# A change to a kernel

A Trainium2 kernel in raw Bass. Each change is traced through the code before it is run; then its result is given, and at the end why.

## The inputs

From the reference program:

~~~python
kernel_name = 'mk_seq_postln_d1_jaxref_r8_9f8425'
~~~

The reference program's inputs, by name, type and shape:

~~~text
L0_attn_hidden_states: float32 [8, 512, 128]
L0_attn_Wq: float32 [128, 512]
L0_attn_Wk: float32 [128, 64]
L0_attn_Wv: float32 [128, 64]
L0_attn_Wo: float32 [256, 128]
L0_ffn_wqkv: float32 [2, 128, 1536]
L0_ffn_q_scale: float32 [2, 64]
L0_ffn_k_scale: float32 [2, 64]
L0_ffn_wo: float32 [2, 512, 128]
L0_ffn_ln_g: float32 [2, 128]
L0_ffn_ln_b: float32 [2, 128]
L0_ffn_w1: float32 [2, 128, 682]
L0_ffn_b1: float32 [2, 682]
L0_ffn_w2: float32 [2, 341, 128]
L0_ffn_b2: float32 [2, 128]
~~~

## The kernel

This version passes the check below. Parts that the changes do not touch are left out, as marked.

~~~python
from collections import namedtuple
from contextlib import ExitStack
import concourse.bass as bass
from concourse import mybir
ALU = mybir.AluOpType
ACT = mybir.ActivationFunctionType
F32 = mybir.dt.float32
F32R = mybir.dt.float32r
BF16 = mybir.dt.bfloat16
I32 = mybir.dt.int32
AX_X = mybir.AxisListType.X
P = 128
B, S, C = 8, 512, 128
TT = S // P
LN_EPS = 1e-5
H, KV, D = 8, 2, 32
G = H // KV
NQK = (H + KV) * D
# ... lines 19 to 22 left out
LAYERS, LH, LD, W = 2, 8, 64, 64
INNER = LH * LD
PAIRS = LH // 2
# ... lines 26 to 33 left out
    def __init__(self, sem, per, lead=1, unit=1):
        self.sem, self.per, self.lead, self.unit = sem, per, lead, unit
    def at(self, n, k):
        return n * (self.per * self.unit) + (self.lead * self.per + k) * self.unit
    def past(self, n, k, back=1):
        return n * (self.per * self.unit) + ((self.lead - back) * self.per + k) * self.unit
class TileSignal(Signal):
    def tile(self, n, t, k):
        return self.at(n, t * (self.per // TT) + k)
class Chain:
    def __init__(self, engine, sig, n, passed=None):
        self.engine, self.sig, self.n, self.count, self.passed = engine, sig, n, 0, passed
# ... lines 46 to 60 left out
def global_attention(nc, io, sems, memory, xtok, xs, ident):
    def sb(name, shape, dt=F32):
        return memory.enter_context(nc.sbuf_tensor(name, shape, dt))
# ... lines 64 to 68 left out
    ps = memory.enter_context(nc.psum_tensor("ps_a", [P, 8, 512], F32))
# ... lines 70 to 105 left out
    rden = sb("a_rden", [P, S])
# ... lines 107 to 180 left out
    def gpsimd(pool, following_part, early):
# ... lines 182 to 196 left out
        def gated(n, g):
# ... lines 198 to 201 left out
            pool.tensor_tensor(og[:, g, :], outs[:], rden[:], ALU.mult).then_inc(og_ready.sem, 1)
# ... lines 203 to 559 left out
    def vector(dve, following_part):
# ... lines 561 to 569 left out
        def rotate(n, p, split):
            dve.wait_ge(head_read.sem, head_read.at(n, PIECE["qkv", TT - 1] + 1))
            heads = qkv[p][:, :, 0:NQK].rearrange("p t (h d) -> p t h d", d=D)
            cos = rope[:, :, 0:1, :].to_broadcast([P, TT, NH, RD])
            sin = rope[:, :, 1:2, :].to_broadcast([P, TT, NH, RD])
            hr = RD // 2
            split.add(dve.tensor_tensor(rot[:, 0], heads[:, :, :, 0:RD], cos, ALU.mult))
            split.add(dve.tensor_tensor(rot[:, 1, :, :, 0:hr], heads[:, :, :, hr:RD], sin[:, :, :, 0:hr], ALU.mult))
            split(dve.tensor_tensor(rot[:, 1, :, :, hr:RD], heads[:, :, :, 0:hr], sin[:, :, :, hr:RD], ALU.mult))
            split.add(dve.tensor_tensor(heads[:, :, :, 0:RD], rot[:, 0], rot[:, 1], ALU.add))
# ... lines 580 to 584 left out
        def low_parts(n, p, split):
            heads = qkv[p][:, :, 0:NQK].rearrange("p t (h d) -> p t h d", d=D)
            split.settle()
            split.add(dve.tensor_tensor(q3[:, :, H:NH, D:2 * D].bitcast(F32R), heads[:, :, H:NH, :],
                                        q3[:, :, H:NH, 0:D], ALU.subtract))
            split.add(dve.tensor_tensor(q3[:, :, 0:H, 2 * D:].bitcast(F32R), heads[:, :, 0:H, :],
                                        q3[:, :, 0:H, 0:D], ALU.subtract))
        def silu(n, p, g, bank):
            dve.wait_ge(head_read.sem, head_read.at(n, PIECE["gate", g] + 1))
            dve.wait_ge(rden_link.sem, rden_link.past(n, 3 * g + 3, 2))
            dve.scalar_tensor_tensor(out=gate[p][:, g, :], in0=tanh[:], scalar=1.0,
                                     in1=ps[:, bank, :], op0=ALU.add, op1=ALU.mult).then_inc(gate_ready.sem, 1)
        def reciprocals(n, chain, g, half, ready=2):
            cols = slice(half * S // 2, (half + 1) * S // 2)
            if half == 0:
                dve.wait_ge(outs_ready.sem, outs_ready.at(n, 2 * g + ready))
                dve.wait_ge(og_ready.sem, og_ready.at(n, g))
            chain.add(dve.reciprocal(rden[:, cols], dens[:, cols]))
        def gates(n, p, chain, g):
            chain.settle()
            chain.add(dve.scalar_tensor_tensor(out=rden[:], in0=rden[:], scalar=0.5, in1=gate[p][:, g, :],
                                               op0=ALU.mult, op1=ALU.mult))
# ... lines 607 to 618 left out
        def normalise(n, norm):
            dve.wait_ge(rstd_link.sem, rstd_link.at(n, 2))
            for t in range(TT):
                norm.add(dve.tensor_scalar(y[:, t, :], y[:, t, :], mv[:, t, 0:1], rstd[:, 1, t:t + 1],
                                           ALU.subtract, ALU.mult))
            norm.settle_apart()
        def batch(n, p, cur, nxt, prev):
# ... lines 626 to 635 left out
            if prev:
                reciprocals(n - 1, rden_chain, 0, 0)
            M(2, 0)
            M(2, 1)
            if prev:
                reciprocals(n - 1, rden_chain, 0, 1)
# ... lines 642 to 656 left out
            if prev:
                reciprocals(n - 1, rden_chain, 1, 0)
                reciprocals(n - 1, rden_chain, 1, 1)
                gates(n - 1, 1 - p, rden_chain, 1)
            M(6, 0)
            M(6, 1)
            if prev:
                residual(n - 1, norm, BANK_OF["projected"])
                statistics(norm)
            if nxt:
                silu(n + 1, 1 - p, 1, BANK_OF["gate", 1])
            M(7, 0)
            if prev:
                normalise(n - 1, norm)
            M(7, 1)
            if prev:
                norm.add(dve.tensor_copy(xtok[:, bass.ds((n - 1) * TT, TT), :], y[:]))
        def head(n, p):
            split = Chain(dve, split_link, n, passed)
            rotate(n, p, split)
            high_parts(n, p, split)
            low_parts(n, p, split)
            for g in range(KV):
                silu(n, p, g, FIRST_BANKS[PIECE["gate", g] % len(FIRST_BANKS)])
        def drain(n, p):
            rden_chain = Chain(dve, rden_link, n, passed)
            norm = Chain(dve, norm_link, n, passed)
            for half in range(2):
                reciprocals(n, rden_chain, 0, half, 1)
            gates(n, p, rden_chain, 0)
            advance(following_part)
            advance(following_part)
            for half in range(2):
                reciprocals(n, rden_chain, 1, half)
            gates(n, p, rden_chain, 1)
            advance(following_part)
            residual(n, norm, HEAD_BANK)
            statistics(norm)
            advance(following_part)
            normalise(n, norm)
            norm.add(dve.tensor_copy(xtok[:, bass.ds(n * TT, TT), :], y[:]))
            for _ in following_part:
                pass
        over_batches(dve, head, batch, drain)
    return Programs(sync, gpsimd, tensor, scalar, vector, {"scores_read": (max_ready.sem, max_ready.at(B - 1, 2 * H)),
                                                           "g0_weighted": (pv_done.sem, pv_done.at(B - 1, TT)),
                                                           "weighted": (pv_done.sem, pv_done.at(B - 1, KV * TT))})
def windowed_ffn(nc, io, sems, memory, early, xtok, xs, ident, last):
    def sb(name, shape, dt=F32):
        return memory.enter_context(nc.sbuf_tensor(name, shape, dt))
    signals = []
    def signal(name, per, lead=1, unit=1):
        s = Signal(sems.enter_context(nc.semaphore(name)), per, lead, unit)
        signals.append(s)
        return s
    def tiled(name, each, unit=1):
        s = TileSignal(sems.enter_context(nc.semaphore(name)), TT * each, 2, unit)
        signals.append(s)
        return s
    ps = memory.enter_context(nc.psum_tensor("ps_b", [P, 8, 512], F32))
    QK_BANK, S_BANK, O_BANK = 0, 2, 4
    BANK = {"k": 5, "out": 5, "p0": 6, "v": 6, "p1": 7, "q": 7}
    H_LAG, QK_LAG, V_LAG, Q_LAG, K_LAG, S_LAG, P_LAG, PV_LAG, OUT_LAG = 0, 0, 0, 1, 2, 2, (4, 3), 4, 5
    SUM_LAG, ROT_LAG, QADD_LAG, KADD_LAG, POW_LAG, MIX_LAG = 1, 0, 1, 2, 2, 2
    MAX_LAG, EXP_LAG, DIV_LAG = 2, 2, 3
    wqkv, wo, qs, xpos, tab, mask, maskb, identb, mhalf = early
    hT = sb("b_hT", [P, TT, P])
    sq = sb("b_sq", [P, 2, 2 * INNER])
    ss = sb("b_ss", [P, TT, 2 * LH])
    rn = sb("b_rn", [P, TT, 2 * LH])
    rc = sb("b_rc", [P, 2, 2, INNER])
    rs = sb("b_rs", [P, 2, 2, INNER])
    qk = sb("b_qk", [P, 2, 2, INNER])
    v = sb("b_v", [P, TT, LH, LD])
    vmix = sb("b_vmix", [P, TT, LH, LD])
    qT = sb("b_qT", [P, 2, PAIRS, P])
    KROW = 960
    kT = sb("b_kT", [P, PAIRS, KROW])
    nmax = sb("b_nmax", [P, 2, LH])
    bias = sb("b_bias", [P, 2, LH])
# ... lines 737 to 743 stand in the diff
    cols = sb("c_cols", [P, NCOLS])
    hn = sb("c_hn", [P, TT, C])
    hg = sb("c_hg", [P, 2, S])
    gelu = sb("c_gelu", [P, HT, S])
    mid = sb("c_mid", [P, HT, S])
    stats = sb("c_stats", [P, TT, 6])
    mv = sb("c_mv", [P, TT, 2])
    rstd = sb("c_rstd", [P, 2, TT])
    fstats = sb("f_stats", [P, TT, 6])
    fmv = sb("f_mv", [P, 2, TT, 2])
    frstd = sb("f_rstd", [P, 2, 3, TT])
    BW, CW = 4, 4
    consts_in = sems.enter_context(nc.semaphore("b_consts_in"))
    consts_set = sems.enter_context(nc.semaphore("b_consts_set"))
    mhalf_set = sems.enter_context(nc.semaphore("b_mhalf_set"))
    consts_cast = sems.enter_context(nc.semaphore("b_consts_cast"))
    passed = sems.enter_context(nc.semaphore("b_passed"))
    bw_loaded = signal("bw_loaded", BW, unit=16)
    cw_loaded = signal("cw_loaded", CW, unit=16)
    tab_ready = signal("tab_ready", 6)
    h_ready = tiled("b_h_ready", 1)
    qk_done = tiled("b_qk_done", 1)
    v_done = tiled("b_v_done", 1)
    sq_ready = tiled("b_sq_ready", 1)
    ss_ready = tiled("b_ss_ready", 1)
    rn_link = tiled("b_rn_link", 2)
    rot_ready = tiled("b_rot_ready", 3)
    q_ready = tiled("b_q_ready", 1)
    k_link = tiled("b_k_link", 2)
    v_ready = tiled("b_v_ready", 1)
    vmix_ready = tiled("b_vmix_ready", 2, unit=16)
    q_turned = tiled("b_q_turned", 1)
    k_turned = tiled("b_k_turned", 1)
    qT_ready = tiled("b_qT_ready", 1)
    kT_ready = tiled("b_kT_ready", 1)
    s_done = tiled("b_s_done", 1)
    max_ready = tiled("b_max_ready", 1)
    bias_ready = tiled("b_bias_ready", 1)
    exp_ready = [tiled(f"b_exp_ready{r}", PAIRS) for r in range(2)]
    rden_ready = tiled("b_rden_ready", 1)
    p_ready = [tiled(f"b_p_ready{r}", 1) for r in range(2)]
    p_turned = [tiled(f"b_p_turned{r}", 1) for r in range(2)]
    pT_ready = [tiled(f"b_pT_ready{r}", 1) for r in range(2)]
    pv_done = tiled("b_pv_done", 1)
    oT_ready = tiled("b_oT_ready", 1)
    wo_done = tiled("b_wo_done", 1)
    x_added = tiled("b_x_added", 2)
    h_turned = signal("c_h_turned", 1)
    ln_link = signal("c_ln_link", 3 * TT)
    ln_rstd = signal("c_ln_rstd", 2)
    hn_turned = signal("c_hn_turned", 1)
    hg_ready = signal("c_hg_ready", 1, lead=2)
    up_done = signal("c_up_done", 2 * HT)
    gelu_ready = signal("c_gelu_ready", HT)
    mid_ready = signal("c_mid_ready", HT)
    down_done = signal("c_down_done", 1)
    x_out = signal("c_x_out", 2, lead=B)
    f_turned = signal("f_turned", 1)
    f_link = signal("f_link", 2 + 2 * TT)
    f_rstd = signal("f_rstd_ready", 4, lead=2)
    f_normed = signal("f_normed", TT, lead=2)
    f_stored = signal("f_stored", 1, unit=16)
    def over_tiles(engine, l, step, between=lambda i: None):
        for i in range(2 * TT):
            step(l * B + i // TT, i // TT, i % TT, lambda lag, i=i: lag <= i)
            between(i)
            if l == 0:
                yield
        with engine.Fori(0, B - 2) as m:
            for t in range(TT):
                step(m + (l * B + 2), m + 2, t, lambda lag: True)
        for i in range(OUT_LAG):
            step(l * B + (B + i // TT), B + i // TT, i % TT, lambda lag, i=i: lag > i)
            between(i - OUT_LAG)
    def back(n, t, lag):
        return n + (t - lag) // TT, (t - lag) % TT
    FIRST_TURN, FIRST_RESULT, SECOND_TURN = 1 - OUT_LAG, 2 - OUT_LAG, 3 - OUT_LAG
    TURN_BANK, NORM_BANK, UP_BANK, OUT_BANKS, DOWN_BANK = 0, 1, 2, (6, 1), 7
    def up_bank(n, i, a):
        return UP_BANK + 2 * ((n * HT + i) % 2) + a
    def up_before(n, i):
        return (n * HT + i - 2) // HT, (n * HT + i - 2) % HT
    def load_attention(sp, l):
        sp.dma_start(wqkv[:], io["wqkv"][l]).then_inc(bw_loaded.sem, 16)
        sp.dma_start(wo[:], io["lwo"][l].rearrange("(a p) c -> p a c", p=P)).then_inc(bw_loaded.sem, 16)
        sp.dma_start(qs[:, 0, :], io["qs"][l:l + 1, :].to_broadcast([P, LD])).then_inc(bw_loaded.sem, 16)
        sp.dma_start(qs[:, 1, :], io["ks"][l:l + 1, :].to_broadcast([P, LD])).then_inc(bw_loaded.sem, 16)
# ... lines 831 to 869 left out
    def prepare(pool):
        pool.memset(mhalf[:], -0.5).then_inc(mhalf_set, 1)
        pool.wait_ge(consts_in, 32)
        for i in range(2):
            for c in range(2):
                pool.tensor_copy(maskb[:, i, c], mask[:, i, c:c + 1, :].to_broadcast([P, PAIRS, P])).then_inc(consts_cast, 1)
        pool.tensor_copy(identb[:], ident[:]).then_inc(consts_cast, 1)
        tables(pool, 0)
    def tables(pool, l):
# ... lines 879 to 881 left out
        for j in range(2):
            s = qs[:, j:j + 1, :].to_broadcast([P, TT, LD])
            pool.tensor_tensor(tab[:, :, j, 0, :], xpos[:, :, j, 0, :], s, ALU.mult).then_inc(tab_ready.sem, 1)
            pool.tensor_tensor(tab[:, :, j, 1, 0:hd], xpos[:, :, j, 1, 0:hd], s[:, :, hd:LD], ALU.mult).then_inc(tab_ready.sem, 1)
            pool.tensor_tensor(tab[:, :, j, 1, hd:LD], xpos[:, :, j, 1, hd:LD], s[:, :, 0:hd], ALU.mult).then_inc(tab_ready.sem, 1)
    def gpsimd(pool):
# ... lines 888 to 897 left out
        def clamp(n, t):
            pool.wait_ge(ss_ready.sem, ss_ready.tile(n, t, 1))
            for r in range(2):
                pool.wait_ge(exp_ready[r].sem, exp_ready[r].tile(n, t - TT, PAIRS))
# ... lines 902 to 917 left out
        def scale_keys(n, t):
            x = qk[:, t % 2, 1, :].rearrange("p (h d) -> p h d", d=LD)
            nrm = rn[:, t, LH:].rearrange("p (h o) -> p h o", o=1).to_broadcast([P, LH, LD])
            pool.wait_ge(rn_link.sem, rn_link.tile(n, t, 2))
            pool.wait_ge(k_link.sem, k_link.tile(n, t, 1))
            pool.tensor_tensor(x, x, nrm, ALU.mult).then_inc(k_link.sem, 1)
        def step(n, b, t, there):
            if there(KADD_LAG):
                add_keys(*back(n, t, KADD_LAG))
            if there(POW_LAG):
                clamp(*back(n, t, POW_LAG))
            if there(H_LAG):
                copy_h(n, b, t)
            if there(POW_LAG):
                norms(*back(n, t, POW_LAG))
            if there(KADD_LAG):
                scale_keys(*back(n, t, KADD_LAG))
            if there(QADD_LAG):
                add_queries(*back(n, t, QADD_LAG))
        def scales(n):
            pool.wait_ge(ln_link.sem, ln_link.at(n, 2 * TT))
            pool.tensor_scalar(rstd[:, 0, :], mv[:, :, 1], LN_EPS, None, ALU.add).then_inc(ln_rstd.sem, 1)
            pool.wait_ge(ln_rstd.sem, ln_rstd.at(n, 1))
            pool.tensor_tensor(rstd[:, 1, :], rstd[:, 0, :], mhalf[:, 0:TT], ALU.pow).then_inc(ln_rstd.sem, 1)
        def final_scales(n):
            r, m = frstd[:, n % 2], fmv[:, n % 2]
            pool.wait_ge(f_link.sem, f_link.at(n, 2 + 2 * TT))
            pool.wait_ge(f_normed.sem, f_normed.at(n - 2, TT))
            pool.sem_inc(passed, 1)
            pool.tensor_scalar(r[:, 0, :], m[:, :, 1], LN_EPS, None, ALU.add).then_inc(f_rstd.sem, 1)
            pool.tensor_scalar(r[:, 2, :], m[:, :, 0], -1.0, None, ALU.mult).then_inc(f_rstd.sem, 1)
            pool.wait_ge(f_rstd.sem, f_rstd.at(n, 1))
            pool.tensor_tensor(r[:, 1, :], r[:, 0, :], mhalf[:, 0:TT], ALU.pow).then_inc(f_rstd.sem, 1)
            pool.wait_ge(f_rstd.sem, f_rstd.at(n, 3))
            pool.tensor_tensor(r[:, 2, :], r[:, 2, :], r[:, 1, :], ALU.mult).then_inc(f_rstd.sem, 1)
        def between(l, i):
            if l == 0 and i == 0:
                clear()
        pool.wait_ge(mhalf_set, 1)
        pool.wait_ge(*last["scores_read"])
        for l in range(LAYERS):
            yield from over_tiles(pool, l, step, lambda i, l=l: between(l, i))
            for b in range(B):
                scales(l * B + b)
                if b == 1 and l < LAYERS - 1:
                    tables(pool, l + 1)
                if l == LAYERS - 1 and b >= 3:
                    final_scales(b - 3)
            if l == LAYERS - 1:
                for b in range(B - 3, B):
                    final_scales(b)
    def tensor(pe):
        pe.wait_ge(consts_cast, 5)
        def x_bank(name):
            return ps[:, BANK[name], :]
        def project_qk(n, t):
            pe.wait_ge(h_ready.sem, h_ready.tile(n, t, 1))
            pe.wait_ge(rot_ready.sem, rot_ready.tile(n, t - 1, 3))
            for j in range(2):
                last = pe.matmul(ps[:, QK_BANK + j, :], hT[:, t, :], wqkv[:, j * INNER:(j + 1) * INNER],
                                 start=True, stop=True)
            last.then_inc(qk_done.sem, 1)
        def project_v(n, t, there):
            if there(P_LAG[0]):
                pe.wait_ge(pT_ready[0].sem, pT_ready[0].tile(n, t + V_LAG - P_LAG[0], 1))
            else:
                pe.wait_ge(v_ready.sem, v_ready.tile(n, t - 1, 1))
            pe.wait_ge(h_ready.sem, h_ready.tile(n, t, 1))
            pe.matmul(x_bank("v"), hT[:, t, :], wqkv[:, 2 * INNER:], start=True, stop=True).then_inc(v_done.sem, 1)
        def turn_q(n, t, there):
            if there(P_LAG[1]):
                pe.wait_ge(pT_ready[1].sem, pT_ready[1].tile(n, t + Q_LAG - P_LAG[1], 1))
            else:
                pe.wait_ge(qT_ready.sem, qT_ready.tile(n, t - 1, 1))
            pe.wait_ge(q_ready.sem, q_ready.tile(n, t, 1))
            for a in range(PAIRS):
                last = pe.transpose(x_bank("q")[:, a * P:(a + 1) * P], qk[:, t % 2, 0, a * P:(a + 1) * P], ident[:])
            last.then_inc(q_turned.sem, 1)
        def turn_k(n, t, there):
            if there(OUT_LAG + 1):
# ... lines 998 to 1003 stand in the diff
            last.then_inc(k_turned.sem, 1)
        def scores(n, t):
            pe.wait_ge(qT_ready.sem, qT_ready.tile(n, t, 1))
            pe.wait_ge(kT_ready.sem, kT_ready.tile(n, t, 1))
            for r in range(2):
                pe.wait_ge(exp_ready[r].sem, exp_ready[r].tile(n, t - 1, PAIRS))
            pe.sem_inc(passed, 1)
            for c in range(2):
                for r in range(2):
                    rows = slice(LD * r, LD * r + LD)
                    pe.matmul(ps[W * c:W * c + W, S_BANK + r, :], identb[rows, rows],
                              maskb[rows, 0 if t == 0 else 1, c].rearrange("p a s -> p (a s)"), start=True, stop=False)
            even, odd = t * W, TT * W + t * W
            before = TT * W + (t - 1) % TT * W
            for a in range(PAIRS):
                for c, other in ((0, before), (1, odd)):
                    for r in range(2):
                        rows = slice(LD * r, LD * r + LD)
                        k = kT[rows, a, even:even + 2 * (other - even)].rearrange("p (x y) -> p x y", x=2)[:, :, 0:W]
                        out = ps[W * c:W * c + W, S_BANK + r, a * P:(a + 1) * P].rearrange("p (x y) -> p x y", x=2)
                        last = pe.matmul(out, qT[rows, t % 2, a, W * c:W * c + W], k, start=False, stop=a == PAIRS - 1)
            last.then_inc(s_done.sem, 1)
        def turn_probs(n, t, r, there):
            if r == 0:
                if there(V_LAG + 1):
                    pe.wait_ge(v_ready.sem, v_ready.tile(n, t + P_LAG[0] - V_LAG - 1, 1))
                else:
                    pe.wait_ge(pT_ready[0].sem, pT_ready[0].tile(n, t - 1, 1))
            else:
                if there(Q_LAG + 1):
                    pe.wait_ge(qT_ready.sem, qT_ready.tile(n, t + P_LAG[1] - Q_LAG - 1, 1))
                else:
                    pe.wait_ge(pT_ready[1].sem, pT_ready[1].tile(n, t - 1, 1))
            pe.wait_ge(p_ready[r].sem, p_ready[r].tile(n, t, 1))
            for a in range(PAIRS):
                last = pe.transpose(x_bank(f"p{r}")[:, a * P:(a + 1) * P], probs[:, t % 2, r * PAIRS + a, :], ident[:])
            last.then_inc(p_turned[r].sem, 1)
        def weighted(n, t):
            for r in range(2):
                pe.wait_ge(pT_ready[r].sem, pT_ready[r].tile(n, t, 1))
            pe.wait_ge(vmix_ready.sem, vmix_ready.tile(n, t, 2))
            pe.wait_ge(oT_ready.sem, oT_ready.tile(n, t - 1, 1))
            for a in range(PAIRS):
                for c, values in ((0, vmix), (1, v)):
                    for r in range(2):
                        last = pe.matmul(ps[LD * r:LD * r + LD, O_BANK, a * P + W * c:a * P + W * c + W],
                                         values[:, t, 2 * a + r, :], pT[:, t % 2, r, a, W * c:W * c + W],
                                         start=True, stop=True)
            last.then_inc(pv_done.sem, 1)
        def out_project(n, t, there):
            if there(K_LAG):
# ... lines 1055 to 1060 stand in the diff
            last.then_inc(wo_done.sem, 1)
        def step(n, b, t, there):
            if there(K_LAG):
                turn_k(*back(n, t, K_LAG), there)
            if there(QK_LAG):
                project_qk(*back(n, t, QK_LAG))
            if there(S_LAG):
                scores(*back(n, t, S_LAG))
            for r in range(2):
                if there(P_LAG[r]):
                    turn_probs(*back(n, t, P_LAG[r]), r, there)
            if there(OUT_LAG):
                out_project(*back(n, t, OUT_LAG), there)
            if there(V_LAG):
                project_v(*back(n, t, V_LAG), there)
            if there(Q_LAG):
                turn_q(*back(n, t, Q_LAG), there)
            if there(PV_LAG):
                weighted(*back(n, t, PV_LAG))
        def turn_h(n, b):
            if b == 0:
                pe.wait_ge(rot_ready.sem, rot_ready.at(n + B - 1, 3 * TT))
            pe.wait_ge(x_added.sem, x_added.at(n, 2 * TT))
            pe.wait_ge(ln_link.sem, ln_link.past(n, 3 * TT))
            pe.sem_inc(passed, 1)
            for t in range(TT):
                last = pe.transpose(ps[:, TURN_BANK, t * P:(t + 1) * P], xs[:, b, t * P:(t + 1) * P], ident[:])
            last.then_inc(h_turned.sem, 1)
        def turn_hn(n, b, final):
            if final and b >= 3:
                pe.wait_ge(f_link.sem, f_link.at(b - 3, 2))
            pe.wait_ge(ln_link.sem, ln_link.at(n, 3 * TT))
            pe.wait_ge(hg_ready.sem, hg_ready.at(n - 1, 1))
            pe.sem_inc(passed, 1)
            for t in range(TT):
                last = pe.transpose(ps[:, NORM_BANK, t * P:(t + 1) * P], hn[:, t, :], ident[:])
            last.then_inc(hn_turned.sem, 1)
        def up(n, b, i):
            m = HSIZE[i]
            pe.wait_ge(hg_ready.sem, hg_ready.at(n, 1))
            if b == 0 and i == 1:
                pe.wait_ge(x_added.sem, x_added.at(n + B - 1, 2 * TT))
            k, j = up_before(n, i)
            if k >= 0:
                pe.wait_ge(mid_ready.sem, mid_ready.at(k, j + 1))
            pe.sem_inc(passed, 1)
            for a in (1, 0):
                pe.matmul(ps[0:m, up_bank(n, i, a), :], w1[:, a * HID + i * P:a * HID + i * P + m], hg[:, n % 2],
                          start=True, stop=True).then_inc(up_done.sem, 1)
        def down(n, i):
            m = HSIZE[i]
            pe.wait_ge(mid_ready.sem, mid_ready.at(n, i + 1))
            if i == 0:
                pe.wait_ge(x_out.sem, x_out.at(n - 1, 2))
                pe.sem_inc(passed, 1)
            last = pe.matmul(ps[:, DOWN_BANK, :], w2[0:m, i, :], mid[0:m, i, :], start=(i == 0), stop=(i == HT - 1))
            if i == HT - 1:
                last.then_inc(down_done.sem, 1)
        def turn_out(n, b):
            pe.wait_ge(x_out.sem, x_out.at(n, 2))
            pe.wait_ge(f_link.sem, f_link.at(b - 1, 2))
            pe.wait_ge(hg_ready.sem, hg_ready.at(min(n + 2, LAYERS * B - 1), 1))
            pe.sem_inc(passed, 1)
            for t in range(TT):
                for r in range(2):
                    half = slice(64 * r, 64 * r + 64)
                    last = pe.transpose(ps[:, OUT_BANKS[r], 64 * t:64 * t + 64],
                                        xs[half, b, r + t * P:r + (t + 1) * P], ident[half, half])
            last.then_inc(f_turned.sem, 1)
        def ffn(n, b, final):
            up(n, b, 0)
            if b > 0:
                down(n - 1, 1)
            up(n, b, 1)
            if b > 0:
                down(n - 1, 2)
            if b + 1 < B:
                turn_hn(n + 1, b + 1, final)
            if b + 2 < B:
                turn_h(n + 2, b + 2)
# ... lines 1141 to 1168 left out
    def scalar(act):
# ... lines 1170 to 1174 left out
        def keep_v(n, t):
            act.wait_ge(v_done.sem, v_done.tile(n, t, 1))
            act.wait_ge(pv_done.sem, pv_done.tile(n, t - TT, 1))
            act.copy(v[:, t].rearrange("p h d -> p (h d)"), ps[:, BANK["v"], :]).then_inc(v_ready.sem, 1)
        def keep_qT(n, t):
            act.wait_ge(q_turned.sem, q_turned.tile(n, t, 1))
            act.wait_ge(s_done.sem, s_done.tile(n, t - 2, 1))
            act.copy(qT[:, t % 2].rearrange("p a q -> p (a q)"), ps[:, BANK["q"], :]).then_inc(qT_ready.sem, 1)
        def keep_kT(n, t):
# ... lines 1184 to 1186 left out
            act.copy(out, ps[:, BANK["k"], :].rearrange("p (a e d) -> p a e d", e=2, d=W)).then_inc(kT_ready.sem, 1)
        def exponentials(n, t, r):
            act.wait_ge(bias_ready.sem, bias_ready.tile(n, t, 1))
            act.wait_ge(p_turned[r].sem, p_turned[r].tile(n, t - 2, 1))
            for a in range(PAIRS):
                e, h = r * PAIRS + a, 2 * a + r
                act.activation(probs[:, t % 2, e, :], ps[:, S_BANK + r, a * P:(a + 1) * P], ACT.Exp,
                               scale=rn[:, t, h:h + 1], bias=bias[:, t % 2, e:e + 1],
                               accum_out=den[:, t % 2, e:e + 1]).then_inc(exp_ready[r].sem, 1)
        def keep_pT(n, t, r):
            act.wait_ge(p_turned[r].sem, p_turned[r].tile(n, t, 1))
            act.wait_ge(pv_done.sem, pv_done.tile(n, t - 2, 1))
            act.copy(pT[:, t % 2, r].rearrange("p a q -> p (a q)"), ps[:, BANK[f"p{r}"], :]).then_inc(pT_ready[r].sem, 1)
# ... lines 1200 to 1203 left out
        def step(n, b, t, there):
            if there(K_LAG):
                keep_kT(*back(n, t, K_LAG))
            if there(Q_LAG + 1):
                keep_qT(*back(n, t, Q_LAG + 1))
            if there(V_LAG + 1):
                keep_v(*back(n, t, V_LAG + 1))
            if there(QK_LAG):
                squares(*back(n, t, QK_LAG))
            if there(PV_LAG + 1):
                keep_oT(*back(n, t, PV_LAG + 1))
            for r in range(2):
                if there(P_LAG[r]):
                    keep_pT(*back(n, t, P_LAG[r]), r)
            if there(EXP_LAG):
                exponentials(*back(n, t, EXP_LAG), 1)
                exponentials(*back(n, t, EXP_LAG), 0)
        def scale_h(n):
            act.wait_ge(hn_turned.sem, hn_turned.at(n, 1))
            act.wait_ge(up_done.sem, up_done.past(n - 1, 2 * HT))
            act.activation(hg[:, n % 2], ps[:, NORM_BANK, :], ACT.Identity, scale=cols[:, LNG:LNG + 1],
                           bias=cols[:, LNB:LNB + 1]).then_inc(hg_ready.sem, 1)
        def gelus(n, i):
            m = HSIZE[i]
            act.wait_ge(up_done.sem, up_done.at(n, 2 * i + 1))
            act.wait_ge(mid_ready.sem, mid_ready.past(n, i + 1))
            act.activation(gelu[0:m, i, :], ps[0:m, up_bank(n, i, 1), :], ACT.Gelu,
                           bias=cols[0:m, B1G + i:B1G + i + 1]).then_inc(gelu_ready.sem, 1)
        def normalise(b):
            act.wait_ge(f_rstd.sem, f_rstd.at(b, 4))
            for t in range(TT):
                x = xtok[:, b * TT + t, :]
                act.activation(x, x, ACT.Identity, scale=frstd[:, b % 2, 1, t:t + 1],
                               bias=frstd[:, b % 2, 2, t:t + 1]).then_inc(f_normed.sem, 1)
        def ffn(n, b, final):
            gelus(n, 0)
            gelus(n, 1)
            if b + 1 < B:
                scale_h(n + 1)
            gelus(n, 2)
            if final and b >= 3:
                normalise(b - 3)
        for l in range(LAYERS):
            n0 = l * B
            yield from over_tiles(act, l, step)
            act.wait_ge(cw_loaded.sem, cw_loaded.at(l, CW))
            scale_h(n0)
            for b in range(B):
                ffn(n0 + b, b, l == LAYERS - 1)
        for b in range(B - 3, B):
            normalise(b)
    def vector(dve):
        def linker(sig, n):
            return Chain(dve, sig, n, passed)
        def rotate(n, t, *parts):
            p, hd = t % 2, LD // 2
            x, c, s = (z.rearrange("p j (h d) -> p j h d", d=LD)
                       for z in (ps[:, QK_BANK:QK_BANK + 2, :], rc[:, p], rs[:, p]))
            cos = tab[:, t, :, 0:1, :].to_broadcast([P, 2, LH, LD])
            sin = tab[:, t, :, 1:2, :].to_broadcast([P, 2, LH, LD])
            dve.wait_ge(sq_ready.sem, sq_ready.tile(n, t, 1))
            dve.wait_ge(k_link.sem, k_link.tile(n, t - 2, 1))
            for part in parts:
                if part == "low":
                    dve.tensor_tensor(s[:, :, :, 0:hd], x[:, :, :, hd:LD], sin[:, :, :, 0:hd], ALU.mult).then_inc(rot_ready.sem, 1)
                elif part == "high":
                    dve.tensor_tensor(s[:, :, :, hd:LD], x[:, :, :, 0:hd], sin[:, :, :, hd:LD], ALU.mult).then_inc(rot_ready.sem, 1)
                else:
                    dve.tensor_tensor(c, x, cos, ALU.mult).then_inc(rot_ready.sem, 1)
        def square_sums(n, t):
            dve.wait_ge(sq_ready.sem, sq_ready.tile(n, t, 1))
            dve.wait_ge(rn_link.sem, rn_link.tile(n, t - TT, 2))
            dve.tensor_reduce(ss[:, t, :], sq[:, t % 2, :].rearrange("p (h d) -> p h d", d=LD), AX_X,
                              ALU.add).then_inc(ss_ready.sem, 1)
        def maxima(n, t):
            dve.wait_ge(s_done.sem, s_done.tile(n, t, 1))
            dve.tensor_reduce(nmax[:, t % 2, :], ps[:, S_BANK:S_BANK + 2, :].rearrange("p r (a s) -> p (r a) s", s=P), AX_X,
                              ALU.max, negate=True).then_inc(max_ready.sem, 1)
        def biases(n, t):
            dve.wait_ge(max_ready.sem, max_ready.tile(n, t, 1))
            dve.wait_ge(rn_link.sem, rn_link.tile(n, t, 2))
            for r in range(2):
                dve.wait_ge(exp_ready[r].sem, exp_ready[r].tile(n, t - 2, PAIRS))
# ... lines 1287 to 1301 stand in the diff
            for r in range(2):
                x = xs[64 * r:64 * r + 64, b, r + t * P:r + (t + 1) * P]
                dve.tensor_tensor(x, ps[64 * r:64 * r + 64, BANK["out"], 0:P], x, ALU.add).then_inc(x_added.sem, 1)
        def step(n, b, t, there):
# ... lines 1306 to 1312 stand in the diff
                maxima(*back(n, t, MAX_LAG))
            if there(ROT_LAG):
                rotate(*back(n, t, ROT_LAG), "low")
            if there(MAX_LAG):
                biases(*back(n, t, MAX_LAG))
            if there(OUT_LAG):
                on, ot = back(n, t, OUT_LAG)
                add_x(on, b + (t - OUT_LAG) // TT, ot)
            if there(ROT_LAG):
                rotate(*back(n, t, ROT_LAG), "whole", "high")
        def statistics(n):
            link = linker(ln_link, n)
            dve.wait_ge(h_turned.sem, h_turned.at(n, 1))
            dve.wait_ge(ln_rstd.sem, ln_rstd.past(n, 2))
            for t in range(TT):
                link.add(dve.bn_stats(stats[:, t, :], ps[:, TURN_BANK, t * C:(t + 1) * C]))
            link.settle_apart()
            for t in range(TT):
                link.add(dve.bn_aggr(mv[:, t, :], stats[:, t, :]))
        def normalise(n):
            dve.wait_ge(ln_rstd.sem, ln_rstd.at(n, 2))
            dve.wait_ge(hn_turned.sem, hn_turned.past(n, 1))
            dve.sem_inc(passed, 1)
            for t in range(TT):
                dve.tensor_scalar(hn[:, t, :], ps[:, TURN_BANK, t * C:(t + 1) * C], mv[:, t, 0:1], rstd[:, 1, t:t + 1],
                                  ALU.subtract, ALU.mult).then_inc(ln_link.sem, 1)
        def gated(n, i):
            m = HSIZE[i]
            dve.wait_ge(gelu_ready.sem, gelu_ready.at(n, i + 1))
            dve.wait_ge(up_done.sem, up_done.at(n, 2 * i + 2))
            dve.wait_ge(down_done.sem, down_done.past(n, 1))
            dve.scalar_tensor_tensor(out=mid[0:m, i, :], in0=ps[0:m, up_bank(n, i, 0), :], scalar=cols[0:m, B1A + i:B1A + i + 1],
                                     in1=gelu[0:m, i, :], op0=ALU.add, op1=ALU.mult).then_inc(mid_ready.sem, 1)
        def put_x(n, b):
            dve.wait_ge(down_done.sem, down_done.at(n, 1))
            dve.wait_ge(h_turned.sem, h_turned.at(n, 1))
            for r in range(2):
                rows = slice(64 * r, 64 * r + 64)
                x = xs[rows, b, r:r + S]
                dve.scalar_tensor_tensor(out=x, in0=ps[rows, DOWN_BANK, :], scalar=cols[rows, B2:B2 + 1], in1=x,
                                         op0=ALU.add, op1=ALU.add).then_inc(x_out.sem, 1)
        def final_statistics(b):
            link = linker(f_link, b)
            x = xtok[:, b * TT:(b + 1) * TT, :]
            dve.wait_ge(f_turned.sem, f_turned.at(b, 1))
            for r in range(2):
                half = x[:, :, 64 * r:64 * r + 64]
                link.add(dve.tensor_tensor(half, ps[:, OUT_BANKS[r], 0:S // 2].rearrange("p (t c) -> p t c", c=64), half, ALU.add))
            link.settle()
            for t in range(TT):
                link.add(dve.bn_stats(fstats[:, t, :], x[:, t, :]))
            link.settle_apart()
            dve.wait_ge(f_rstd.sem, f_rstd.at(b - 2, 4))
            for t in range(TT):
                link.add(dve.bn_aggr(fmv[:, b % 2, t, :], fstats[:, t, :]))
        def ffn(n, b, final):
            if b + 1 < B:
                normalise(n + 1)
            gated(n, 0)
            gated(n, 1)
            if b > 0:
                put_x(n - 1, b - 1)
            if b + 2 < B:
                statistics(n + 2)
            gated(n, 2)
            if final and b > 0:
                final_statistics(b - 1)
        for l in range(LAYERS):
            n0 = l * B
            def between(i):
                if i == FIRST_TURN:
                    statistics(n0)
                if i == FIRST_RESULT:
                    normalise(n0)
                if i == SECOND_TURN:
                    statistics(n0 + 1)
            dve.wait_ge(tab_ready.sem, tab_ready.at(l, 6))
            dve.sem_inc(passed, 1)
            yield from over_tiles(dve, l, step, between)
            for b in range(B):
# ... lines 1393 to 1396 left out
def build(nc, io):
    with ExitStack() as ctx, ExitStack() as sems:
        def sb(name, shape, dt=F32):
            return ctx.enter_context(nc.sbuf_tensor(name, shape, dt))
# ... lines 1401 to 1403 left out
        early = [sb("b_wqkv", [P, 3 * INNER]), sb("b_wo", [P, PAIRS, C]), sb("b_qs", [P, 2, LD]),
                 sb("b_xpos", [P, TT, 2, 2, LD]), sb("b_tab", [P, TT, 2, 2, LD]), sb("b_mask", [P, 2, 2, P]),
                 sb("b_maskb", [P, 2, 2, PAIRS, P], BF16), sb("b_identb", [P, P], BF16), sb("b_mhalf", [P, 2 * LH])]
# ... lines 1407 to 1479 left out
~~~

## The check

Each version is built for the chip and then run in the instruction-level simulator with its race detector on. The run must end, and the outputs must be finite and agree with the reference within bounds. A version can fail by a data race, a semaphore race, a deadlock, NaN or inf, wrong values, a read of memory that it has not written, or a refusal by the build. The simulator fills memory that was never written with NaN and refuses most reads of bytes that still belong to an earlier tile.

## Change 1, to the kernel above

~~~diff
--- before.py
+++ after.py
@@ -737,7 +737,7 @@
     probs = sb("b_probs", [P, 2, LH, P])
     pT = sb("b_pT", [P, 2, 2, PAIRS, P])
     den = sb("b_den", [P, 2, LH])
-    rden = sb("b_rden", [P, 2, LH, 1])
+    rden = ps[:, BANK["k"], P:P + LH].rearrange("p (h o) -> p h o", o=1)
     oT = sb("b_oT", [P, 2, PAIRS, P])
     w1 = sb("c_w1", [P, 2 * HID])
     w2 = sb("c_w2", [P, HT, C])
@@ -998,6 +998,9 @@
                 pe.wait_ge(x_added.sem, x_added.tile(n, t + K_LAG - OUT_LAG - 1, 2))
             else:
                 pe.wait_ge(kT_ready.sem, kT_ready.tile(n, t - 1, 1))
+            if there(DIV_LAG + 1) and not there(OUT_LAG + 1):
+                for r in range(2):
+                    pe.wait_ge(p_ready[r].sem, p_ready[r].tile(n, t + K_LAG - DIV_LAG - 1, 1))
             pe.wait_ge(k_link.sem, k_link.tile(n, t, 2))
             for a in range(PAIRS):
                 last = pe.transpose(x_bank("k")[:, a * P:(a + 1) * P], qk[:, t % 2, 1, a * P:(a + 1) * P], ident[:])
@@ -1055,6 +1058,9 @@
                 pe.wait_ge(kT_ready.sem, kT_ready.tile(n, t + OUT_LAG - K_LAG, 1))
             else:
                 pe.wait_ge(x_added.sem, x_added.tile(n, t - 1, 2))
+            if there(DIV_LAG):
+                for r in range(2):
+                    pe.wait_ge(p_ready[r].sem, p_ready[r].tile(n, t + OUT_LAG - DIV_LAG, 1))
             pe.wait_ge(oT_ready.sem, oT_ready.tile(n, t, 1))
             for a in range(PAIRS):
                 last = pe.matmul(x_bank("out")[:, 0:P], wo[:, a, :], oT[:, t % 2, a, :], start=(a == 0), stop=(a == PAIRS - 1))
@@ -1287,15 +1293,17 @@
             split = lambda z: z.rearrange("p (r a) -> p r a", a=PAIRS)
             dve.tensor_tensor(split(bias[:, t % 2, :]), split(nmax[:, t % 2, :]),
                               rn[:, t, 0:LH].rearrange("p (a r) -> p r a", r=2), ALU.mult).then_inc(bias_ready.sem, 1)
-        def reciprocals(n, t):
+        def reciprocals(n, t, there):
+            if there(K_LAG):
+                dve.wait_ge(kT_ready.sem, kT_ready.tile(n, t + DIV_LAG - K_LAG, 1))
             for r in range(2):
                 dve.wait_ge(exp_ready[r].sem, exp_ready[r].tile(n, t, PAIRS))
-            dve.reciprocal(rden[:, t % 2, :, 0], den[:, t % 2, :]).then_inc(rden_ready.sem, 1)
+            dve.reciprocal(rden[:, :, 0], den[:, t % 2, :]).then_inc(rden_ready.sem, 1)
         def divide(n, t, r):
             heads = slice(r * PAIRS, (r + 1) * PAIRS)
             x = probs[:, t % 2, heads, :]
             dve.wait_ge(rden_ready.sem, rden_ready.tile(n, t, 1))
-            dve.tensor_tensor(x, x, rden[:, t % 2, heads, :].to_broadcast([P, PAIRS, P]), ALU.mult).then_inc(p_ready[r].sem, 1)
+            dve.tensor_tensor(x, x, rden[:, heads, :].to_broadcast([P, PAIRS, P]), ALU.mult).then_inc(p_ready[r].sem, 1)
         def add_x(n, b, t):
             dve.wait_ge(wo_done.sem, wo_done.tile(n, t, 1))
             dve.wait_ge(h_ready.sem, h_ready.tile(n, min(t + 1, TT - 1), 1))
@@ -1306,7 +1314,7 @@
             if there(SUM_LAG):
                 square_sums(*back(n, t, SUM_LAG))
             if there(DIV_LAG):
-                reciprocals(*back(n, t, DIV_LAG))
+                reciprocals(*back(n, t, DIV_LAG), there)
                 divide(*back(n, t, DIV_LAG), 1)
                 divide(*back(n, t, DIV_LAG), 0)
             if there(MAX_LAG):
~~~

### Trace

1. The diff, hunk by hunk.
 - `rden` moves from SBUF `[P, 2, LH, 1]` (two slots) to PSUM bank 5, columns 128..135, shape `[P, 8, 1]` (one slot).
 - `turn_k` gains waits on `p_ready[0]` and `p_ready[1]` for steps where `there(4) and not there(6)`.
 - `out_project` gains waits on both `p_ready`, tile t+2, if `there(3)`.
 - `reciprocals` gains a wait on `kT_ready` tile t+1 if `there(2)`, and writes the single slot.
 - `divide` reads the single slot.
 - `step` passes `there`.

2. Legality of the new operand. `BANK` and `ps` are bound above the new line. Bytes 512..543 of bank 5 stay inside 2 KiB. `reciprocal` reads SBUF `den` and writes fp32 PSUM. `divide` has one SBUF input (`x`) and one PSUM input. The Trainium skill's PSUM page lets VectorE write 4-byte dtypes there and take at most one tensor input from PSUM, so both are legal. `rden[:, heads, :]` is [P,4,1], broadcast to [P,4,128], and `rden[:, :, 0]` is [P,8], matching `den[:, t % 2, :]`. An integer index on an AP is already used in `r[:, 0, :]`. The printed reader is `divide`, on VectorE. GpSimd lines 902 to 917 are left out; nothing printed there uses `rden`.

3. Users of bank 5 in steady step i (global tile numbers):
 - PE `turn_k(i-2)` writes columns 0..511.
 - ACT `keep_kT(i-2)` reads all of them.
 - DVE `reciprocals(i-3)` writes 128..135, and `divide(i-3, 1)` and `divide(i-3, 0)` read them.
 - PE `out_project(i-5)` writes 0..127.
 - DVE `add_x(i-5)` reads 0..127.

4. Does `reciprocals(i-3)` come after the k use? It waits for `kT_ready.tile(n, t + 3 - 2, 1)`, tile i-2, which `keep_kT(i-2)` increments on completion after `k_turned`. Both the transpose and the ACT read are over.

5. Can `out_project(i-5)` collide in bank 5 with the divides? It waits for tile t+5-3, that is i-3, on both `p_ready` semaphores. Each is incremented by the divide itself. The kT wait, tile t+5-2 = i-2, covers ACT. No PE write overlaps a DVE access.

6. Can `turn_k(i-1)` in step i+1 overwrite `rden` while it is read? It waits for `x_added.tile(n, t + 2 - 5 - 1, 2)`, tile i-5. `add_x(i-5)` waited for `wo_done`, and `out_project(i-5)` waited for both divides of i-3. The chain is made of completions, not of issue order.

7. First steps of a layer, `there = lag <= i`.
 - i=2: `turn_k(0)`; no reciprocal.
 - i=3: `turn_k(1)` waits for kT 0; `there(4)` is false and no divide of this layer exists. `reciprocals(0)` waits for kT 1.
 - i=4: `turn_k(2)` takes the new branch, tile t+2-3-1 = 0, both halves. `reciprocals(1)` waits for kT 2.
 - i=5: `turn_k(3)` waits for p_ready 1. `reciprocals(2)` waits for kT 3. `out_project(0)` waits for kT 3 and p_ready 2.
 - i=6: `there(6)` holds; `turn_k(4)` waits for x_added 0, which covers p_ready 2.
 No gap at the change of branch.

8. Last steps, tiles to 31, `there = lag > i`.
 - Tail 0: `turn_k(30)`, `reciprocals(29)` waits for kT 30.
 - Tail 1: `turn_k(31)`, `reciprocals(30)` waits for kT 31, `out_project(28)` waits for p_ready 30.
 - Tail 2: `there(2)` is false, so `reciprocals(31)` has no kT wait. Could `out_project(28)` still be writing bank 5? `add_x(28)`, earlier on DVE, waited for `wo_done` 28. `out_project(29)` waits for p_ready 31 since 3 > 2.
 - Tails 3 and 4: no reciprocal; the skipped wait was already met by `out_project(29)` on the same queue.

9. One slot instead of two: does `reciprocals(t+1)` overwrite values that `divide(t, 0)` still reads? Issue order on DVE need not be relied on. In steady state the kT wait reaches `turn_k`, then x_added, then `out_project`, then p_ready of t (step 6). In steps 4 and 5 it reaches p_ready through the new `turn_k` waits. In step 6, `reciprocals(3)` waits for kT 4, which needed x_added 0 and so p_ready 2. In tail 2, `wo_done` 28 carries p_ready 30. The read after write is held by `rden_ready.tile(n, t, 1)`.

10. Deadlock. DVE step i now needs ACT `keep_kT(i-2)` and PE `turn_k(i-2)`, each first in its own step i, plus Pool `scale_keys(i-2)` in step i.
 - PE step i-1 waits for p_ready of i-4 at the latest (`turn_probs`, `out_project`), from DVE step i-1, and, among others, for pT, q and oT of step i-1.
 - ACT step i-1 ends with exponentials needing `bias_ready` i-3, from DVE step i-1.
 - Pool `clamp(i-2)` needs `ss_ready` i-2 from DVE step i-1; `add_keys` lines are left out but need rotation i-2.
 None of these needs a divide of i-3 or a maximum of i-2. DVE step i's `rotate` already waited for `sq_ready` i, from ACT `squares(i)`, queued behind `keep_kT(i-2)`, with `project_qk(i)` queued behind `turn_k(i-2)`. So the wait only moves ahead of the divides and `maxima`.
 The new `p_ready[0]` wait in `out_project` sits behind `turn_probs(i-3, 1)`, which needs `p_ready[1]` i-3, and `divide(..., 0)` follows it directly. No cycle.

11. The interleaved drain of global attention: DVE `drain` calls `advance` before `normalise`; its definition is left out. Wherever step 3 lands, it already needed ACT and PE step 3 by the same rotate wait, before later DVE work. Bank 5 is already wholly owned by `turn_k` from step 2, so earlier `ps_a` users are settled by then.

12. The FFN uses bank 5 as `up_bank`. With HT = 3, `n*HT` is 0 or 24 at b = 0, so i=0 takes banks 2 and 3; i=1 takes 4 and 5 and waits for `x_added.at(n + B - 1, 2 * TT)`, which is past every divide.

13. Accumulate state: `out_project` uses start=True on 0..127. The Trainium skill's PSUM page says that this clears bits over the whole bank, not data, and `rden` is dead by then. DVE writes do not alter the bits, and the next writer of 128..135 is a transpose that does not accumulate onto them. Values stay fp32 and unchanged.

14. Semaphores: the new waits are on existing monotone counters, each with its same single producer engine. Tile numbers below zero do not arise under the `there` guards. Four waits before a PE instruction already occur in `weighted`.

15. Weighing: no fault found. The riskiest access is the DVE write of bank 5 between `keep_kT` and `out_project`; the kT wait in `reciprocals` and the `p_ready` waits in `out_project` close it, with the `turn_k` branch covering steps 4 and 5. The forecast is a pass; the remaining doubt lies in left-out lines.

Verdict before the run: it passes the check (chance of passing: 86 in 100).

### Result

The version passed the check. It also gave the right result on a Trainium2 chip.

## Why change 1 passed

A near version failed with a data race:

~~~text
PsumBankConflict: PSUM bank conflict (core 0): PE WRITE(ps_b) and the earlier DVE READ(ps_b) both use PSUM bank 5, partitions 0-31, and nothing orders them: the earlier instruction is DVE instruction #395 and engine PE is only synchronized with DVE instructions through #394.
Prior Instruction I-9034 : DVE TensorTensor wait:S[b_rden_ready]>=11 out=[dt.float32@b_probs_set:[[2048, 128], [1, 512]]] in=[dt.float32@b_probs_set:[[2048, 128], [1, 512]], dt.float32@ps_b_set+2688:[[4096, 128], [1, 4], [0, 128]]] op=AluOpType.mult  update:S[b_p_ready0]++1
[cut]
~~~

From that version to this one:

~~~diff
--- before.py
+++ after.py
@@ -999,5 +999,5 @@
             else:
                 pe.wait_ge(kT_ready.sem, kT_ready.tile(n, t - 1, 1))
-            if there(DIV_LAG + 1):
+            if there(DIV_LAG + 1) and not there(OUT_LAG + 1):
                 for r in range(2):
                     pe.wait_ge(p_ready[r].sem, p_ready[r].tile(n, t + K_LAG - DIV_LAG - 1, 1))
@@ -1059,4 +1059,7 @@
             else:
                 pe.wait_ge(x_added.sem, x_added.tile(n, t - 1, 2))
+            if there(DIV_LAG):
+                for r in range(2):
+                    pe.wait_ge(p_ready[r].sem, p_ready[r].tile(n, t + OUT_LAG - DIV_LAG, 1))
             pe.wait_ge(oT_ready.sem, oT_ready.tile(n, t, 1))
             for a in range(PAIRS):
~~~

`rden` now shares bank 5 with `turn_k`, `keep_kT`, `out_project` and `add_x`. The weakest place is `out_project`. It writes only columns 0..127, but the divides of a tile two later may still be reading columns 128..135. The Trainium skill's PSUM page forbids two engines in one bank and quadrant at once, even on disjoint columns.

The near version kept `p_ready` waits in `turn_k` but had none in `out_project`. Its DVE read is at element 2688 = 5·512 + 128, the r=0 half of `rden`. `wait:S[b_rden_ready]>=11` is 8 + 2 + 1, so the instruction is `divide` for tile 2, r=0, in step 5.

The message does not name the PE write. It is likely `out_project(0)`, because `turn_k(4)` already waited for both divides of tile 2. PE knew DVE only through #394, likely the r=1 divide, whose `p_ready[1]` had been awaited in `turn_probs(2, 1)`.

This version waits on `p_ready[r].tile(n, t + OUT_LAG - DIV_LAG, 1)` for both r, which covers that read. From step 6 on, `turn_k` inherits the order through `x_added`. Its own new waits are needed only in steps 4 and 5. On the other side, `reciprocals` waits on `kT_ready`, so the DVE write follows the transpose and the ACT copy.

The trace in hindsight. Steps 5, 6 and 9 decided it: the both-half wait in `out_project`, its inheritance by `turn_k`, and the single slot's reuse. Step 10 also saw that `turn_probs(i-3, 1)` covers only `p_ready[1]`, which is the gap the near version hit.

Step 13 is false at a layer's end: "the next writer of 128..135 is a transpose". After tile 31 it is the `up` matmul for i=1, a=1, into bank 5, which has `start=True`; the conclusion stands.

Step 11 and the `add_keys` part of step 10 rested on left-out lines. Step 12's HT = 3 is inferred from calls, not printed. The pass settles for this kernel that no deadlock or conflict arises there, and the chip run separately gave the right result.

To carry over. When a buffer moves into a PSUM bank shared with another engine, check each later access of another engine to that bank, even on disjoint columns, for a wait, its own or inherited through other waits, that covers the last read of every half, since a wait on the earlier half's semaphore alone leaves the later half unordered.
